# A change to a kernel

A Trainium2 kernel in raw Bass. Each change is traced through the code before it is run; then its result is given, and at the end why.

## The inputs

From the reference program:

~~~python
kernel_name = 'mk_seq_preln_d1_jaxref_r2_7df2fe'
_drawn_inputs = setup_inputs
def setup_inputs(seed: int=0):
    np.random.seed(seed)
    _w = jnp.asarray
    def _L0_attn_setup():
        import jax, jax.numpy as jnp
        import numpy as np
        from jax import lax
        N_EMBD = 512
        N_HEAD = 16
        HEAD_DIM = N_EMBD // N_HEAD
        EPS = 1e-06
        B, T = (4, 1024)
        def _feature_map(x):
            return jax.nn.elu(x) + 1.0
        key = jax.random.key(seed)
        ks = jax.random.split(key, 5)
        scale = 1.0 / np.sqrt(N_EMBD)
        return {'x': jax.random.normal(ks[0], (B, T, N_EMBD), jnp.float32), 'W_attn': jax.random.normal(ks[1], (N_EMBD, 3 * N_EMBD), jnp.float32) * scale, 'b_attn': jax.random.normal(ks[2], (3 * N_EMBD,), jnp.float32) * 0.01, 'W_proj': jax.random.normal(ks[3], (N_EMBD, N_EMBD), jnp.float32) * scale, 'b_proj': jax.random.normal(ks[4], (N_EMBD,), jnp.float32) * 0.01}
    _L0_attn_in = _L0_attn_setup()
    def _L0_ffn_setup():
        import jax, jax.numpy as jnp
        import numpy as np
        FP8_MAX = 448.0
        SCALE = 1.0
        _FP8_DTYPE = getattr(jnp, 'float8_e4m3fn', jnp.float16)
        def quantize_e4m3(t, scale):
            return jnp.clip(t / scale, -FP8_MAX, FP8_MAX).astype(_FP8_DTYPE)
        key = jax.random.key(seed)
        kx, kw = jax.random.split(key)
        B, N, C, F = (8, 2048, 512, 512)
        x = jax.random.normal(kx, (B, N, C), dtype=jnp.float32)
        weight = jax.random.normal(kw, (F, C), dtype=jnp.float32) * 0.02
        bias = jnp.zeros((F,), dtype=jnp.float32)
        return {'x': x, 'weight': weight, 'bias': bias}
    _L0_ffn_in = _L0_ffn_setup()
    _d = {'L0_attn_x': _L0_attn_in['x'], 'L0_attn_W_attn': _L0_attn_in['W_attn'], 'L0_attn_b_attn': _L0_attn_in['b_attn'], 'L0_attn_W_proj': _L0_attn_in['W_proj'], 'L0_attn_b_proj': _L0_attn_in['b_proj'], 'L0_ffn_weight': _L0_ffn_in['weight'], 'L0_ffn_bias': _L0_ffn_in['bias']}
    _x0 = _d['L0_attn_x']
    _d['L0_attn_x'] = jax.random.normal(jax.random.fold_in(jax.random.key(seed), 1), (8, 1024, 512), dtype=_x0.dtype)
    del _x0
    return _d
def setup_inputs(seed=0):
    import zlib
    import numpy as np
    out = dict(_drawn_inputs(seed))
    spreads = {'L0_ffn_bias': (0.0, 0.1)}
    factors = {'L0_attn_b_attn': 4.521, 'L0_attn_b_proj': 4.684}
    for name, (base, spread) in spreads.items():
        noise = np.random.default_rng([zlib.crc32(name.encode()), seed]).standard_normal(out[name].shape)
        drawn = base * np.exp(spread * noise) if base else spread * noise
        out[name] = jnp.asarray(drawn.astype(out[name].dtype))
    for name, factor in factors.items():
        out[name] = (out[name] * factor).astype(out[name].dtype)
    return out
~~~

## The kernel

This version passes the check below. Parts that the changes do not touch are left out, as marked.

~~~python
from contextlib import ExitStack
import concourse.bass as bass
from concourse import mybir
ALU = mybir.AluOpType
ACT = mybir.ActivationFunctionType
AX = mybir.AxisListType
F32 = mybir.dt.float32
F16 = mybir.dt.float16
BF16 = mybir.dt.bfloat16
F8 = mybir.dt.float8e4
I32 = mybir.dt.int32
I16 = mybir.dt.int16
D = 512
B = 8
T = 1024
P = 128
HALF = P // 2
W = 33
NT = B * T // P
NB = NT // 4
PER = T // P
LN_EPS = 1e-5
DEN_EPS = 1e-6
NX = 14
NR = 4
NV = 5
ORDER = (0, 4, 1, 5, 2, 6, 3, 7, 8, 9, 10, 11)
ORDER_0 = (0, 1, 2, 3, 4, 5, 6, 7, 8, 9, 10, 11)
FEATURES = (0, 4, 1, 5, 2, 6, 3, 7)
FEATURES_0 = (0, 1, 2, 3, 4, 5, 6, 7)
PIECES = ((0, 256), (256, 512), (512, 1024), (1024, 1536))
PARTS = ((0, 128), (128, 256), (256, 384), (384, 512), (512, 768), (768, 1024), (1024, 1280), (1280, 1536))
def qkv_count(j, i):
    return 12 * j + (ORDER if j else ORDER_0).index(i) + 1
def part_of(i):
    return [c > i * P for _, c in PARTS].index(True) if i < 8 else len(PARTS) - 1
def piece_of(col):
    return [c > col for _, c in PIECES].index(True)
def phi_count(j, i):
    return 8 * j + (FEATURES if j else FEATURES_0).index(i) + 1
def tail(n):
    return n >= NT - 4
def chunks(n):
    j, c = divmod(n, 4)
    if n < NT - 6:
        return [(j + 1, 3 * c), (j + 1, 3 * c + 1)], [(j + 1, 3 * c + 2)]
    if n == NT - 6:
        return [(NB - 1, 6), (NB - 1, 7)], []
    return [(NB - 1, 8 + n - (NT - 5))] if n < NT - 1 else [], []
def sides():
    return [(i, slice(i * D // 2, (i + 1) * D // 2)) for i in range(2)]
class Engine:
    def __init__(self, e):
        self.e = e
        self.seen = {}
    def wait_ge(self, sem, value):
        if self.seen.get(sem.name, 0) < value:
            self.e.wait_ge(sem, value)
            self.seen[sem.name] = value
def build(nc, x_d, wa_d, ba_d, wp_d, bp_d, wf_d, bf_d, out_d):
    ctx = ExitStack()
    with ctx:
        def sb(name, shape, dt):
            return ctx.enter_context(nc.sbuf_tensor(name, shape, dt))
        def psum(name):
            return ctx.enter_context(nc.psum_tensor(name, [P, 512], F32))
        def sem(name):
            return ctx.enter_context(nc.semaphore(f"s_{name}"))
# ... lines 69 to 105 left out
        R = [psum(f"R{i}") for i in range(NR)]
        S = ctx.enter_context(nc.psum_tensor("S", [P, 4, D], F32))
        Y = S[:, :, 4 * HALF:4 * HALF + 4 * W]
        UN = [wm[:, 7 * i + 4:7 * i + 5] for i in range(5)]
        UP = [wm[:, 7 * i + 5:7 * i + 6] for i in range(5)]
        UN_V, UN_P = wm[:, 41:42], wm[:, 42:43]
# ... lines 112 to 128 left out
        s_t1, s_qkv, s_score, s_ktr, s_delta = sem("t1"), sem("qkv"), sem("score"), sem("ktr"), sem("delta")
        s_av, s_ty, s_proj, s_ffn, s_t2, s_most = sem("av"), sem("ty"), sem("proj"), sem("ffn"), sem("t2"), sem("most")
        s_xth, s_size, s_wh, s_relu, s_whi = sem("xth"), sem("size"), sem("wh"), sem("relu"), sem("whi")
        s_xhi, s_ktok, s_q, s_wph, s_spread = sem("xhi"), sem("ktok"), sem("q"), sem("wph"), sem("spread")
# ... lines 133 to 144 left out
        def weights(first, end):
            third, at = divmod(first, D)
            return raw[:, third, :, at:at + end - first]
        def four(t):
            return t.rearrange("p (g m) -> p g m", g=4)
        def heads(t):
            return t.rearrange("p (h i) -> p h i", h=16)
        def scored(a):
            rows = half_rows(a)
            return S[rows, :, 0:4 * HALF].rearrange("p h (g t) -> p h g t", g=4)
        def causal_over(a):
            return causal[half_rows(a), :].unsqueeze(1).unsqueeze(1).broadcast_to([HALF, 4, 4, HALF])
        def parts(n):
            j, c = divmod(n, 4)
            return qk[j % 2], v1[:, n % NV, :, :, :], j, c
        def half_rows(a):
            return slice(a * HALF, (a + 1) * HALF)
        def tokens(n, a):
            c = n % 4
            return slice(c * P + a * HALF, c * P + (a + 1) * HALF), half_rows(a)
        block = ctx.enter_context(nc.Block())
        @block.tensor
        def _(e):
            pe = Engine(e)
            ring = {"n": 0, "free": [None] * NR}
            def take(key, freed, value):
                r = ring["n"] % NR
                ring["n"] += 1
                if ring["free"][r]:
                    pe.wait_ge(*ring["free"][r])
                ring["free"][r] = (freed, value)
                bank[key] = R[r]
                return R[r]
            def matmul(out, a, b, start, stop):
                return e.matmul(out, a, b, start=start, stop=stop, skip_group_check=True)
            def transposes(out, ins):
                for i, a in enumerate(ins):
                    last = e.transpose(out[:, i * P:(i + 1) * P], a, ident[:, :])
                return last
            def t1(m):
                out = take(("t1", m), s_xtl, m + 1)
                pe.wait_ge(s_ident, 2)
                pe.wait_ge(s_xn, m + 1)
                transposes(out, [xn[:, m % 2, k * P:(k + 1) * P] for k in range(4)]).then_inc(s_t1, 1)
            def warm(times):
                pe.wait_ge(s_ident, 2)
                for _ in range(times):
                    e.transpose(S[:, 0, 0:P], ident[:, :], ident[:, :])
            def most(i):
                out = take(("most", i), s_all, i + 1)
                pe.wait_ge(s_ident, 2)
                if i == 3:
                    pe.wait_ge(s_peak, 1)
                else:
                    pe.wait_ge(s_size, min(i, 3) + 1)
                matmul(out[:, 0:P], wm[:, 7 * i:7 * i + 1].broadcast_to([P, P]), ident[:, :], True, True).then_inc(s_most, 1)
            def proj_qkv(j, i):
                t = i - 8
                xh, xl = xt[j % 2][:, 0:4, :], xt[j % 2][:, 4:8, :]
                if i < 8:
                    out = take(("qkv", j, i), s_relu, phi_count(j, i))
                    for t in range(4):
                        if j:
                            pe.wait_ge(s_xt[t], 16 * j)
                    cols = slice(i * P, (i + 1) * P)
                    if i or j:
                        pe.wait_ge(s_wl, part_of(i) + 1)
                        mms = [(a[:, k, cols], b[:, k, :]) for k in range(4) for a, b in ((wh, xh), (wh, xl), (wl, xh))]
                    else:
                        pe.wait_ge(s_wh, 1)
                        pe.wait_ge(s_xth, 4)
                        mms = [(a[:, k, cols], b[:, k, :]) for a, b in ((wh, xh), (wh, xl), (wl, xh)) for k in range(4)]
                else:
                    out = take(("qkv", j, i), s_v, 4 * j + t + 1)
                    if j:
                        pe.wait_ge(s_xt[t], 16 * j)
                    pe.wait_ge(s_wl, len(PARTS))
                    cols = slice(t * P, (t + 1) * P)
                    mms = [(a[:, k, cols], b[:, k, 2 * D:]) for k in range(4)
                           for a, b in ((xh, wh), (xh, wl), (xl, wh))]
                for m, (a, b) in enumerate(mms):
                    if i == j == 0 and m == 4:
                        pe.wait_ge(s_xtl, 4)
                    if i == j == 0 and m == 8:
                        most(1)
                        pe.wait_ge(s_wl, 1)
                    mm = matmul(out[:, :], a, b, m == 0, m == 11)
                mm.then_inc(s_qkv, 1)
            def k_tokens():
                out = take("ktok", s_ktok, 1)
                for g in range(4):
                    pe.wait_ge(s_phi, phi_count(0, 4 + g))
                transposes(out, [qk[0][:, 4 + g, 0:P] for g in range(4)]).then_inc(s_ktr, 1)
            def update(n):
                src, v, j, c = parts(n)
                passes = n % PER < PER - 1
                out = [take(("delta", n, 0), s_mid, n + 1)]
                if passes:
                    out.append(take(("delta", n, 1), s_state, n + 2))
                pe.wait_ge(s_ktok, n + 1)
                pe.wait_ge(s_v, n + 1)
                for g in range(4):
                    for a in range(len(out)):
                        rows = tokens(n, a)[1]
                        for h in range(4):
                            at = 4 * g + h
                            mm = matmul(out[a][32 * h:32 * h + 32, g * W:(g + 1) * W],
                                        ktok[rows, n % 2, 32 * at:32 * at + 32], v[rows, a, at, :], True, True)
                mm.then_inc(s_delta, 1)
            def scores(n):
                src, v, j, c = parts(n)
                if n:
                    pe.wait_ge(s_y, n)
                for g in range(4):
                    pe.wait_ge(s_phi, phi_count(j, g))
                    pe.wait_ge(s_phi, phi_count(j, 4 + g))
                    for a in range(2):
                        cols, out = tokens(n, a)
                        for h in range(4):
                            rows = slice(32 * h, 32 * h + 32)
                            mm = matmul(S[out, h, g * HALF:(g + 1) * HALF], src[rows, 4 + g, cols], src[rows, g, cols],
                                        True, True)
                mm.then_inc(s_score, 1)
            def values(n):
                src, v, j, c = parts(n)
                pe.wait_ge(s_smd, n + 1)
                pe.wait_ge(s_q, n + 1)
                pe.wait_ge(s_v, n + 1)
                pe.wait_ge(s_spread, n + 1)
                pe.wait_ge(s_near, n + 1)
                for g in range(4):
                    for h in range(4):
                        for i in range(4):
                            a, b = divmod(i, 2)
                            at = g * HALF + 32 * b
                            mm = matmul(Y[32 * i:32 * i + 32, h, g * W:(g + 1) * W], sm[:, h, a, at:at + 32],
                                        v[:, a, 4 * g + h, :], True, True)
                mm.then_inc(s_av, 1)
            def t_y(n):
                out = take(("ty", n), s_ytl, n - NT + 5)
                pe.wait_ge(s_y, n + 1)
                transposes(out, [y[:, h * P:(h + 1) * P] for h in range(4)]).then_inc(s_ty, 1)
            def proj(n, first=0, end=12):
                out = take(("proj", n), s_x1, n + 1) if first == 0 else bank["proj", n]
                pe.wait_ge(s_wpl, 1)
                if tail(n):
                    pe.wait_ge(s_yth, n - NT + 5)
                else:
                    pe.wait_ge(s_yt[n % 2], 16 * (n // 2 + 1))
                mms = [(a + h, b, h) for a, b in ((0, wph), (0, wpl), (4, wph)) for h in range(4)]
                for i, (k, b, h) in list(enumerate(mms))[first:end]:
                    if tail(n) and i == 8:
                        pe.wait_ge(s_ytl, n - NT + 5)
                    mm = matmul(out[:, :], yt[:, n % 2, k, :], b[:, h, :], i == 0, i == 11)
                if end == 12:
                    mm.then_inc(s_proj, 1)
            def last_proj():
                n = NT - 1
                pe.wait_ge(s_yth, 4)
                for side, cols in sides():
                    out = take(("proj", n, side), s_x1, NT + side)
                    for i, (k, b, h) in enumerate([(a + h, b, h) for a, b in ((0, wph), (0, wpl), (4, wph)) for h in range(4)]):
                        if i == 8:
                            pe.wait_ge(s_ytl, 4)
                        mm = matmul(out[:, 0:D // 2], yt[:, n % 2, k, :], b[:, h, cols], i == 0, i == 11)
                    mm.then_inc(s_proj, 1)
            def last_t2():
                n = NT - 1
                for side, cols in sides():
                    out = take(("t2", n, side), s_x28, NT + side)
                    pe.wait_ge(*((s_x2r, 1) if side else (s_x2, NT)))
                    transposes(out, [x2[:, n % 2, k * P:(k + 1) * P] for k in (2 * side, 2 * side + 1)]).then_inc(s_t2, 1)
            def last_ffn():
                n = NT - 1
                out = [take(("ffn", n, 0), s_o16, NT), take(("ffn", n, 1), s_o16r, 1)]
                for half_k in range(2):
                    pe.wait_ge(s_x2d, half_k + 1)
                    for side, cols in sides():
                        for k in (2 * half_k, 2 * half_k + 1):
                            mm = matmul(out[side][:, 0:D // 2], x2t[:, n % 2, k, :], wft[:, k, cols], k == 0, k == 3)
                        if half_k:
                            mm.then_inc(s_ffn, 1)
            def t2(n):
                if n >= NT - 2:
                    out = take(("t2", n), s_x28, n + 1)
                    pe.wait_ge(s_x2, n + 1)
                    transposes(out, [x2[:, n % 2, k * P:(k + 1) * P] for k in range(4)]).then_inc(s_t2, 1)
            def ffn(n):
                out = take(("ffn", n), s_o16, n + 1)
                pe.wait_ge(s_wft, 64)
                if n >= NT - 2:
                    pe.wait_ge(s_x2b, n + 1)
                else:
                    pe.wait_ge(s_x2t[n % 2], 16 * (n // 2 + 1))
                for k in range(4):
                    mm = matmul(out[:, :], x2t[:, n % 2, k, :], wft[:, k, :], k == 0, k == 3)
                mm.then_inc(s_ffn, 1)
            def ahead(made):
                for j, s in made:
                    proj_qkv(j, ORDER[s])
            warm(16)
            t1(0)
            t1(1)
            warm(3)
            t1(2)
            most(0)
            t1(3)
            warm(4)
            for i in range(12):
                proj_qkv(0, i)
                if i in (1, 4, 11):
                    most((1, 4, 11).index(i) + 2)
                if i == 9:
                    k_tokens()
            update(0)
            for n in range(NT + 2):
                if n < NT:
                    if not tail(n):
                        scores(n)
                    ahead(chunks(n)[0])
                    if tail(n - 1):
                        t_y(n - 1)
                    if n:
                        ahead(chunks(n)[1])
                    if n == NT - 1:
                        proj(n - 1, 0, 4)
                    values(n)
                    if n == 0:
                        ahead(chunks(n)[1])
                if n == NT - 1:
                    proj(n - 1, 4, 12)
                    t_y(n)
                elif n == NT:
                    last_proj()
                elif 1 <= n < NT:
                    proj(n - 1)
                if n + 1 < NT and tail(n + 1):
                    update(n + 1)
                    scores(n + 1)
                if n == NT:
                    ffn(n - 3)
                    t2(n - 2)
                    pe.wait_ge(s_y, NT)
                    warm(8)
                    last_t2()
                    ffn(n - 2)
                    last_ffn()
                elif n == 3:
                    ffn(0)
                    ffn(1)
                elif 4 <= n < NT - 1:
                    ffn(n - 2)
                if n + 1 < NT and not tail(n + 1):
                    update(n + 1)
        @block.scalar
        def _(e):
            act = Engine(e)
            def copy(out, in_, **more):
                return e.activation(out, in_, ACT.Copy, **more)
            def phi(j, i):
                dst = qk[j % 2]
                u = phi_count(j, i) - 1
                act.wait_ge(s_qkv, qkv_count(j, i))
                act.wait_ge(s_bqk, 16)
                if j >= 2:
                    act.wait_ge(s_av, 4 * j - 4)
                e.activation(dst[:, i, :], bank["qkv", j, i][:, :], ACT.Exp, scale=UN[piece_of(i * P)], bias=bqk[:, i:i + 1])
                if u >= 2:
                    act.wait_ge(s_phi, u - 1)
                e.activation(rel[:, u % 2, :], bank["qkv", j, i][:, :], ACT.Relu, scale=UN[piece_of(i * P)],
                             bias=bqk[:, i:i + 1]).then_inc(s_relu, 1)
            def attn_size(i):
                cols = slice(*PIECES[i])
                act.wait_ge(s_wa[i], 16)
                e.activation(wl[:, :, cols].bitcast(BF16), weights(*PIECES[i]), ACT.Abs,
                             accum_out=wm[:, 7 * i:7 * i + 1]).then_inc(s_size, 1)
            def proj_size():
                act.wait_ge(s_wp, 64)
                e.activation(wpl[:, :, :].bitcast(BF16), raw_p, ACT.Abs, accum_out=wm[:, 28:29]).then_inc(s_size, 1)
            def attn_weight(i):
                piece = piece_of(PARTS[i][0])
                act.wait_ge(s_up, piece + 1)
                copy(wh[:, :, slice(*PARTS[i])], weights(*PARTS[i]), scale=UP[piece]).then_inc(s_wh, 1)
            def proj_weight():
                act.wait_ge(s_up, 5)
                copy(wph[:, :, :], raw_p, scale=UP[4]).then_inc(s_wph, 1)
            def ffn_half():
                act.wait_ge(s_wl, part_of(7) + 1)
                act.wait_ge(s_wfc, 4)
                copy(w_hi, w_f, scale=0.5, saturate=False).then_inc(s_whi, 1)
            def ln1_parts(m):
                act.wait_ge(s_xn, m + 1)
                if m >= 8:
                    act.wait_ge(s_xt[m % 4], 16 * (m // 4 - 1))
                copy(xnhl[:, m % 4, 0, :], xn[:, m % 2, :]).then_inc(s_xhi, 1)
            def k_tokens(n):
                dst = ktok[:, n % 2, :]
                if n == 0:
                    act.wait_ge(s_ktr, 1)
                    copy(dst, bank["ktok"][:, :]).then_inc(s_ktok, 1)
                    return
                act.wait_ge(s_kt[n % 2], 16 * ((n + 1) // 2))
                if n >= 2:
                    act.wait_ge(s_delta, n - 1)
                words = dst.bitcast(I16).rearrange("p (d w) -> p w d", w=2)
                for w in range(2):
                    made = copy(words[:, w, :], kt[:, n % 2, 4 * w:4 * w + 4, :].rearrange("p g d -> p (g d)"))
                made.then_inc(s_ktok, 1)
            def queries(n):
                src, v, j, c = parts(n)
                for g in range(4):
                    act.wait_ge(s_phi, phi_count(j, g))
                act.wait_ge(s_wl, len(PARTS))
                if n:
                    act.wait_ge(s_av, n)
                for a in range(2):
                    for p in range(2):
                        q = src[half_rows(p), 0:4, tokens(n, a)[0]].unsqueeze(1).broadcast_to([HALF, 2, 4, HALF])
                        dst = sm[half_rows(1 - a), 2 * p:2 * p + 2, a, :].rearrange("p h (g t) -> p h g t", g=4)
                        made = copy(dst, q)
                made.then_inc(s_q, 1)
            def spread(n):
                v = v1[:, n % NV, :, :, :].rearrange("p a (g h) w -> p a g h w", g=4)
                act.wait_ge(s_one, 2)
                if n >= NV:
                    act.wait_ge(s_av, n - NV + 1)
                for a in range(2):
                    act.wait_ge(*((s_mid, n + 1) if a else (s_state, n + 1)))
                    held = mid if a else state[:, n % 2, :]
                    for h in range(2 * a, 4):
                        at, rows = HALF * (1 - a) + 32 * (h % 2), slice(32 * h, 32 * h + 32)
                        made = copy(v[at:at + 32, a, :, h, :], held[rows, :].rearrange("p (g w) -> p g w", g=4))
                made.then_inc(s_spread, 1)
            def t2(n):
                i = n % 2
                if n >= NT - 2:
                    act.wait_ge(s_t2, n - NT + 3)
                    act.wait_ge(s_x2b, n)
                    copy(x28[:, :], bank["t2", n][:, :], saturate=False).then_inc(s_x28, 1)
                    act.wait_ge(s_x28, n + 1)
                    act.wait_ge(s_ffn, n - 1)
                    copy(x2t[:, i, :, :], four(x28[:, :])).then_inc(s_x2b, 1)
                    return
                act.wait_ge(s_x2, n + 1)
                if n:
                    act.wait_ge(s_x2b, n)
                copy(x28[:, :], x2[:, i, :], saturate=False).then_inc(s_x28, 1)
                act.wait_ge(s_x28, n + 1)
                if n >= 2:
                    act.wait_ge(s_x2t[i], 16 * (n // 2))
                copy(x2b[:, i, :], x28[:, :]).then_inc(s_x2b, 1)
            def last_t2():
                n = NT - 1
                for side, cols in sides():
                    act.wait_ge(s_t2, 2 + side)
                    act.wait_ge(s_x2b, n)
                    copy(x28[:, cols], bank["t2", n, side][:, 0:D // 2], saturate=False).then_inc(s_x28, 1)
            def last_ffn():
                n = NT - 1
                act.wait_ge(s_ffn, NT)
                act.wait_ge(s_res, n - 1)
                copy(o16[:, n % 2, 0:D // 2], bank["ffn", n, 0][:, 0:D // 2]).then_inc(s_o16, 1)
            def values(n):
                if not tail(n):
                    act.wait_ge(s_y, n + 1)
                    if n >= 2:
                        act.wait_ge(s_yt[n % 2], 16 * (n // 2))
                    copy(yhl[:, n % 2, 0, :], y[:, :]).then_inc(s_yh, 1)
            def t_y(n):
                act.wait_ge(s_ty, n - NT + 5)
                act.wait_ge(s_proj, n - 1)
                copy(yt[:, n % 2, 0:4, :], four(bank["ty", n][:, :])).then_inc(s_yth, 1)
            def ffn(n):
                act.wait_ge(s_ffn, n + 1)
                if n >= 2:
                    act.wait_ge(s_res, n - 1)
                copy(o16[:, n % 2, :], bank["ffn", n][:, :]).then_inc(s_o16, 1)
            def ahead(made):
                for j, s in made:
                    if s < 8:
                        phi(j, ORDER[s])
            def t1(m):
                act.wait_ge(s_t1, m + 1)
                copy(xt[0][:, 0:4, m * P:(m + 1) * P], four(bank["t1", m][:, :])).then_inc(s_xth, 1)
            t1(0)
            t1(1)
            attn_size(0)
            t1(2)
            t1(3)
            attn_weight(0)
            attn_weight(1)
            attn_size(1)
            attn_size(2)
            attn_weight(2)
            attn_weight(3)
            phi(0, 0)
            attn_weight(4)
            phi(0, 1)
            attn_weight(5)
            ln1_parts(4)
            phi(0, 2)
            ln1_parts(5)
            phi(0, 3)
            attn_weight(6)
            phi(0, 4)
            attn_weight(7)
            phi(0, 5)
            ln1_parts(6)
            phi(0, 6)
            ln1_parts(7)
            phi(0, 7)
            queries(0)
            k_tokens(0)
            proj_size()
            ffn_half()
            for n in range(NT + 2):
                j, c = divmod(n, 4)
                if n < NT:
                    if n == 0:
                        spread(n)
                    if n >= 2 and not tail(n):
                        t2(n - 2)
                    if n == 0:
                        ahead(chunks(n)[0][:1])
                        proj_weight()
                        ahead(chunks(n)[0][1:])
                        k_tokens(n + 1)
                        ahead(chunks(n)[1])
                        values(n)
                        queries(n + 1)
                        ln1_parts(n + 8)
                    else:
                        ahead(chunks(n)[0])
                    if tail(n - 1):
                        t_y(n - 1)
                        ffn(n - 3)
                    if tail(n):
                        t2(n - 2)
                    if n:
                        if n + 1 < NT:
                            k_tokens(n + 1)
                        ahead(chunks(n)[1])
                        if n + 8 < NT:
                            ln1_parts(n + 8)
                        if n + 1 < NT:
                            queries(n + 1)
                        values(n)
                if n == NT - 1:
                    t_y(n)
                if n == NT:
                    t2(n - 2)
                    last_t2()
                if n + 1 < NT and tail(n + 1):
                    spread(n + 1)
                if n == 3:
                    ffn(0)
                    ffn(1)
                elif 4 <= n <= NT and not (n < NT - 1 and tail(n)):
                    ffn(n - 2)
                if n == NT:
                    last_ffn()
                if n + 1 < NT and not tail(n + 1):
                    spread(n + 1)
        @block.vector
        def _(e):
            dve = Engine(e)
            def stats(src, row, s_bn, s_var, n):
                e.bn_stats(row[:, 0:6], src).then_inc(s_bn, 1)
                dve.wait_ge(s_bn, 2 * n + 1)
                e.bn_aggr(row[:, 6:8], row[:, 0:6]).then_inc(s_bn, 1)
                dve.wait_ge(s_bn, 2 * n + 2)
                e.tensor_scalar(row[:, 8:9], row[:, 6:7], -1.0, None, ALU.mult)
                e.tensor_scalar(row[:, 9:10], row[:, 7:8], LN_EPS, None, ALU.add).then_inc(s_var, 1)
            def ln1(m):
                dve.wait_ge(s_x[m % NX], 16 * (m // NX + 1))
                if m >= 4:
                    dve.wait_ge(s_xn, m - 3)
                stats(xs[:, m % NX, :], st1[:, m % 4, :], s_bn1, s_var1, m)
            def phi(j, i):
                u = phi_count(j, i)
                dve.wait_ge(s_relu, u)
                e.scalar_tensor_tensor(qk[j % 2][:, i, :], qk[j % 2][:, i, :], 1.0, rel[:, (u - 1) % 2, :],
                                       ALU.min, ALU.add).then_inc(s_phi, 1)
            def v_out(j, t):
                dve.wait_ge(s_qkv, qkv_count(j, 8 + t))
                dve.wait_ge(s_bv, 1)
                n = 4 * j + t
                dve.wait_ge(s_one, 2)
                if n >= NV:
                    dve.wait_ge(s_av, n - NV + 1)
                for a in range(2):
                    rows = half_rows(a)
                    made = e.scalar_tensor_tensor(v1[rows, n % NV, a, :, 0:32], heads(bank["qkv", j, 8 + t][rows, :]),
                                                  UN_V[rows], heads(bv[rows, :]), ALU.mult, ALU.add)
                made.then_inc(s_v, 1)
            def scores(n):
                dve.wait_ge(s_score, n + 1)
                dve.wait_ge(s_causal, 3)
                if n:
                    dve.wait_ge(s_av, n)
                for a in range(2):
                    dst = sm[half_rows(a), :, a, :].rearrange("p h (g t) -> p h g t", g=4)
                    made = e.tensor_tensor(dst, scored(a), causal_over(a), ALU.mult)
                made.then_inc(s_smd, 1)
            def no_state():
                e.memset(state[:, 0, :], 0.0).then_inc(s_state, 1)
            def update(n):
                dve.wait_ge(s_delta, n + 1)
                dve.wait_ge(s_state, n + 1)
                dve.wait_ge(s_spread, n)
                dve.wait_ge(s_near, n)
                e.tensor_tensor(mid[:, :], bank["delta", n, 0][:, 0:4 * W], state[:, n % 2, :], ALU.add).then_inc(s_mid, 1)
                if n % PER < PER - 1:
                    dve.wait_ge(s_mid, n + 1)
                    e.tensor_tensor(state[:, (n + 1) % 2, :], bank["delta", n, 1][:, 0:4 * W], mid[:, :],
                                    ALU.add).then_inc(s_state, 1)
                elif n + 1 < NT:
                    e.memset(state[:, (n + 1) % 2, :], 0.0).then_inc(s_state, 1)
            def values(n):
                out = Y.rearrange("p h (g w) -> p h g w", w=W)
                inv = den[:, :].rearrange("p (h g) -> p h g", h=4).unsqueeze(3)
                dve.wait_ge(s_av, n + 1)
                dve.wait_ge(s_y, n)
                e.tensor_scalar(inv, out[:, :, :, 32:33], DEN_EPS, None, ALU.add).then_inc(s_den, 1)
                dve.wait_ge(s_den, n + 1)
                e.reciprocal(den[:, :], den[:, :]).then_inc(s_dinv, 1)
                dve.wait_ge(s_dinv, n + 1)
                if tail(n - 1):
                    dve.wait_ge(s_ty, n - NT + 4)
                elif n:
                    dve.wait_ge(s_yl, n)
                    dve.wait_ge(s_yh, n)
                dst = y[:, :].rearrange("p (h g i) -> p h g i", h=4, g=4)
                e.tensor_tensor(dst, out[:, :, :, 0:32], inv.broadcast_to([P, 4, 4, 32]), ALU.mult).then_inc(s_y, 1)
            def t_y(n):
                dve.wait_ge(s_yth, n - NT + 5)
                e.tensor_tensor(yt[:, n % 2, 4:8, :], four(bank["ty", n][:, :]), yt[:, n % 2, 0:4, :],
                                ALU.subtract).then_inc(s_ytl, 1)
            def proj(n):
                x = xs[:, n % NX, :]
                dve.wait_ge(s_proj, n + 1)
                dve.wait_ge(s_xb, n + 1)
                e.scalar_tensor_tensor(x, bank["proj", n][:, :], UN_P, x, ALU.mult, ALU.add).then_inc(s_x1, 1)
            def ln2(n):
                dve.wait_ge(s_x1, n + 1)
                if n >= 4:
                    dve.wait_ge(s_x2, n - 3)
                stats(xs[:, n % NX, :], st2[:, n % 4, :], s_bn2, s_var2, n)
            def last_proj():
                n = NT - 1
                x, row = xs[:, n % NX, :], st2[:, n % 4, :]
                dve.wait_ge(s_xb, n + 1)
                for side, cols in sides():
                    dve.wait_ge(s_proj, NT + side)
                    e.scalar_tensor_tensor(x[:, cols], bank["proj", n, side][:, 0:D // 2], UN_P, x[:, cols],
                                           ALU.mult, ALU.add).then_inc(s_x1, 1)
                    dve.wait_ge(s_x1, NT + side)
                    e.bn_stats(bn[:, 6 * side:6 * side + 6], x[:, cols]).then_inc(s_bn2, 1)
                dve.wait_ge(s_x2, n - 3)
                dve.wait_ge(s_bn2, 2 * n + 2)
                e.bn_aggr(row[:, 6:8], bn[:, :]).then_inc(s_bn2, 1)
                dve.wait_ge(s_bn2, 2 * n + 3)
                e.tensor_scalar(row[:, 8:9], row[:, 6:7], -1.0, None, ALU.mult).then_inc(s_bn2, 1)
                e.tensor_scalar(row[:, 9:10], row[:, 7:8], LN_EPS, None, ALU.add).then_inc(s_var2, 1)
            def last_norm():
                n = NT - 1
                row = st2[:, n % 4, :]
                cols = sides()[1][1]
                dve.wait_ge(s_bn2, 2 * n + 4)
                dve.wait_ge(s_rs2, NT)
                dve.wait_ge(s_x28, n - 1)
                e.tensor_scalar(x2[:, n % 2, cols], xs[:, n % NX, cols], row[:, 8:9], row[:, 10:11],
                                ALU.add, ALU.mult).then_inc(s_x2r, 1)
            def last_t2():
                n = NT - 1
                dve.wait_ge(s_ffn, n - 1)
                for side, cols in sides():
                    dve.wait_ge(s_x28, NT + side)
                    e.tensor_copy(x2t[:, n % 2, 2 * side:2 * side + 2, :],
                                  x28[:, cols].rearrange("p (g m) -> p g m", g=2)).then_inc(s_x2d, 1)
            def last_ffn():
                n = NT - 1
                x, cols = xs[:, n % NX, :], sides()[1][1]
                dve.wait_ge(s_ffn, NT + 1)
                e.tensor_copy(o16[:, n % 2, cols], bank["ffn", n, 1][:, 0:D // 2]).then_inc(s_o16r, 1)
                dve.wait_ge(s_o16r, 1)
                dve.wait_ge(s_x1b, NT + 1)
                e.tensor_tensor(x[:, cols], o16[:, n % 2, cols], x[:, cols], ALU.add).then_inc(s_res, 1)
            def ffn(n):
                x = xs[:, n % NX, :]
                dve.wait_ge(s_o16, n + 1)
                dve.wait_ge(s_x1b, n + 1)
                e.tensor_tensor(x, o16[:, n % 2, :], x, ALU.add).then_inc(s_res, 1)
            def ahead(made):
                for j, s in made:
                    if s < 8:
                        phi(j, ORDER[s])
                    else:
                        v_out(j, s - 8)
            def peak(src, dst, axes):
                return e.tensor_reduce(dst, src, axes, ALU.max, apply_absolute_value=True)
            def pow2(dst, src):
                return e.tensor_scalar(dst.bitcast(I32), src.bitcast(I32), 0x7F800000, None, ALU.bitwise_and)
            def scale(i):
                at = 7 * i
                dve.wait_ge(s_most, i + 1)
                e.tensor_reduce(wm[:, at + 1:at + 2], bank["most", i][:, 0:P], AX.X, ALU.max).then_inc(s_all, 1)
                dve.wait_ge(s_all, i + 1)
                e.tensor_scalar(wm[:, at + 2:at + 3], wm[:, at + 1:at + 2], 2.0 ** -80, 2.0 ** 80,
                                ALU.max, ALU.min).then_inc(s_range, 1)
                dve.wait_ge(s_range, 3 * i + 1)
                pow2(wm[:, at + 3:at + 4], wm[:, at + 2:at + 3]).then_inc(s_range, 1)
                dve.wait_ge(s_range, 3 * i + 2)
                e.tensor_scalar(wm[:, at + 4:at + 5], wm[:, at + 3:at + 4], 2.0 ** (-13 if i == 3 else -14), None,
                                ALU.mult).then_inc(s_range, 1)
                dve.wait_ge(s_range, 3 * i + 3)
                e.reciprocal(wm[:, at + 5:at + 6], wm[:, at + 4:at + 5]).then_inc(s_up, 1)
            def v_peak():
                dve.wait_ge(s_wa[3], 16)
                peak(raw[:, 2, :, :], wm[:, 21:22], AX.XY).then_inc(s_peak, 1)
            def t1_parts(m):
                cols = slice(m * P, (m + 1) * P)
                dve.wait_ge(s_xth, m + 1)
                e.tensor_tensor(xt[0][:, 4:8, cols], four(bank["t1", m][:, :]), xt[0][:, 0:4, cols],
                                ALU.subtract).then_inc(s_xtl, 1)
            def attn_weight(i):
                dve.wait_ge(s_wh, i + 1)
                cols = slice(*PARTS[i])
                e.scalar_tensor_tensor(wl[:, :, cols], weights(*PARTS[i]), UP[piece_of(PARTS[i][0])], wh[:, :, cols],
                                       ALU.mult, ALU.subtract).then_inc(s_wl, 1)
            def v_scale():
                dve.wait_ge(s_bva, 16)
                dve.wait_ge(s_up, 4)
                peak(bv[:, :], wm[:, 36:37], AX.X).then_inc(s_vs, 1)
                dve.wait_ge(s_vs, 1)
                e.scalar_tensor_tensor(wm[:, 37:38], wm[:, 24:25], 2.0 * D, wm[:, 36:37],
                                       ALU.mult, ALU.add).then_inc(s_vs, 1)
                dve.wait_ge(s_vs, 2)
                pow2(wm[:, 38:39], wm[:, 37:38]).then_inc(s_vs, 1)
                dve.wait_ge(s_vs, 3)
                e.tensor_scalar(wm[:, 39:40], wm[:, 38:39], 2.0 ** -14, None, ALU.mult).then_inc(s_vs, 1)
                dve.wait_ge(s_vs, 4)
                e.reciprocal(wm[:, 40:41], wm[:, 39:40]).then_inc(s_vs, 1)
                dve.wait_ge(s_vs, 5)
                e.tensor_tensor(UN_V, UN[3], wm[:, 40:41], ALU.mult)
                e.tensor_scalar(bv[:, :], bv[:, :], wm[:, 40:41], None, ALU.mult).then_inc(s_bv, 1)
            def proj_scale():
                scale(4)
                dve.wait_ge(s_up, 5)
                e.tensor_tensor(UN_P, UN[4], wm[:, 39:40], ALU.mult)
            def proj_weight():
                dve.wait_ge(s_wph, 1)
                e.scalar_tensor_tensor(wpl[:, :, :], raw_p, UP[4], wph[:, :, :],
                                       ALU.mult, ALU.subtract).then_inc(s_wpl, 1)
            def ffn_low():
                dve.wait_ge(s_wfc, 4)
                e.tensor_scalar(w_lo, w_f, 240.0, -240.0, ALU.min, ALU.max, saturate=False).then_inc(s_wfd, 1)
            def ffn_high():
                dve.wait_ge(s_whi, 1)
                dve.wait_ge(s_wfd, 1)
                e.scalar_tensor_tensor(w_hi, w_hi, 2.0, w_lo, ALU.mult, ALU.subtract, saturate=False).then_inc(s_wfd, 1)
            def ffn_round():
                dve.wait_ge(s_wfd, 2)
                e.tensor_scalar(w_hi, w_hi, 1.5 * 2.0 ** 23, -1.5 * 2.0 ** 23, ALU.add, ALU.add,
                                saturate=False).then_inc(s_wfd, 1)
            e.memset(pair[:, :], 0.0).then_inc(s_pair, 1)
            dve.wait_ge(s_pair, 1)
            for h in range(2):
                e.memset(pair[32 * h:32 * h + 32, h:h + 1], 1.0).then_inc(s_pair, 1)
            no_state()
            for m in range(4):
                ln1(m)
            t1_parts(0)
            t1_parts(1)
            scale(0)
            t1_parts(2)
            t1_parts(3)
            attn_weight(0)
            attn_weight(1)
            scale(1)
            attn_weight(2)
            attn_weight(3)
            scale(2)
            phi(0, 0)
            ln1(4)
            attn_weight(4)
            ln1(5)
            phi(0, 1)
            v_peak()
            attn_weight(5)
            phi(0, 2)
            scale(3)
            phi(0, 3)
            ln1(6)
            attn_weight(6)
            phi(0, 4)
            attn_weight(7)
            ln1(7)
            phi(0, 5)
            phi(0, 6)
            v_scale()
            phi(0, 7)
            v_out(0, 0)
            v_out(0, 1)
            ffn_low()
            v_out(0, 2)
            v_out(0, 3)
            update(0)
            proj_scale()
            for n in range(NT + 2):
                if n < NT:
                    if n == 1:
                        ahead(chunks(0)[1])
                    if not tail(n):
                        scores(n)
                    if n == 1:
                        proj_weight()
                    if n + 8 < NT:
                        ln1(n + 8)
                    if n == 1:
                        ffn_high()
                    if n == 2:
                        ffn_round()
                    if tail(n - 1):
                        t_y(n - 1)
                        if n == NT - 1:
                            ln2(n - 2)
                        values(n)
                    ahead(chunks(n)[0])
                    if n:
                        ahead(chunks(n)[1])
                    if tail(n - 1):
                        if n < NT - 1:
                            ffn(n - 3)
                    else:
                        values(n)
                if 1 <= n < NT:
                    proj(n - 1)
                if n == NT - 1:
                    ffn(n - 3)
                    t_y(n)
                if 1 <= n < NT and n != NT - 2:
                    ln2(n - 1)
                if n == NT:
                    last_proj()
                if n + 1 < NT:
                    update(n + 1)
                    if tail(n + 1):
                        scores(n + 1)
                if n == NT:
                    last_norm()
                    ffn(n - 3)
                    last_t2()
                    ffn(n - 2)
                    last_ffn()
                elif n == 3:
                    ffn(0)
                    ffn(1)
                elif 4 <= n < NT - 4:
                    ffn(n - 2)
        @block.gpsimd
        def _(e):
            pool = Engine(e)
            def norm(dst, src, row, s_rs, s_done, n):
                e.tensor_tensor(row[:, 10:11], row[:, 9:10], half[:, :], ALU.pow).then_inc(s_rs, 1)
                pool.wait_ge(s_rs, n + 1)
                return e.tensor_scalar(dst, src, row[:, 8:9], row[:, 10:11], ALU.add, ALU.mult).then_inc(s_done, 1)
            def ln1(m):
                pool.wait_ge(s_var1, m + 1)
                pool.wait_ge(s_half, 1)
                if 2 <= m < 6:
                    pool.wait_ge(s_t1, m - 1)
                elif m >= 6:
                    pool.wait_ge(s_xlo, m - 5)
                norm(xn[:, m % 2, :], xs[:, m % NX, :], st1[:, m % 4, :], s_rs1, s_xn, m)
            def spread(n):
                v = v1[:, n % NV, :, :, :].rearrange("p a (g h) w -> p a g h w", g=4)
                pool.wait_ge(s_pair, 3)
                pool.wait_ge(s_one, 2)
                if n >= NV:
                    pool.wait_ge(s_av, n - NV + 1)
                pool.wait_ge(s_mid, n + 1)
                held = mid[0:HALF, :].rearrange("p (g w) -> p g w", g=4).unsqueeze(2).broadcast_to([HALF, 4, 2, W])
                rows = pair[:, :].unsqueeze(1).unsqueeze(3).broadcast_to([HALF, 4, 2, W])
                e.tensor_tensor(v[0:HALF, 1, :, 0:2, :], held, rows, ALU.mult).then_inc(s_near, 1)
            def k_split(n):
                src, v, j, c = parts(n)
                for g in range(4):
                    pool.wait_ge(s_phi, phi_count(j, 4 + g))
                if n >= 3:
                    pool.wait_ge(s_kt[n % 2], 16 * ((n - 1) // 2))
                words = src[:, 4:8, c * P:(c + 1) * P].bitcast(I16).rearrange("p g (t w) -> p w g t", w=2)
                for w in range(2):
                    made = e.tensor_copy(khl[:, n % 2, w, :].rearrange("p (g t) -> p g t", g=4), words[:, w, :, :])
                made.then_inc(s_khl, 1)
            def ln1_parts(m):
                pool.wait_ge(s_xhi, m - 3)
                if m >= 8:
                    pool.wait_ge(s_xt[m % 4], 16 * (m // 4 - 1))
                e.tensor_tensor(xnhl[:, m % 4, 1, :], xn[:, m % 2, :], xnhl[:, m % 4, 0, :],
                                ALU.subtract).then_inc(s_xlo, 1)
            def ffn_sum(f):
                pool.wait_ge(s_wfd, 3)
                e.tensor_tensor(w_b[:, f, :], w_hi[:, f, :], w_lo[:, f, :], ALU.add).then_inc(s_wfs, 1)
            def add_bp(m):
                x = xs[:, m % NX, :]
                pool.wait_ge(s_xn, m + 1)
                pool.wait_ge(s_bias, 32)
                e.tensor_tensor(x, x, bp[:, :], ALU.add).then_inc(s_xb, 1)
            def values(n):
                if not tail(n):
                    pool.wait_ge(s_yh, n + 1)
                    if n >= 2:
                        pool.wait_ge(s_yt[n % 2], 16 * (n // 2))
                    e.tensor_tensor(yhl[:, n % 2, 1, :], y[:, :], yhl[:, n % 2, 0, :], ALU.subtract).then_inc(s_yl, 1)
            def proj(n):
                x = xs[:, n % NX, :]
                pool.wait_ge(s_var2, n + 1)
                if n >= 2:
                    pool.wait_ge(s_x28, n - 1)
                norm(x2[:, n % 2, :], x, st2[:, n % 4, :], s_rs2, s_x2, n)
            def add_bf(n):
                x = xs[:, n % NX, :]
                pool.wait_ge(s_x2, n + 1)
                e.tensor_tensor(x, x, bf[:, :], ALU.add).then_inc(s_x1b, 1)
# ... lines 970 to 983 left out
            def last_ffn():
                n = NT - 1
                x, cols = xs[:, n % NX, :], sides()[0][1]
                pool.wait_ge(s_o16, NT)
                pool.wait_ge(s_x1b, NT)
                e.tensor_tensor(x[:, cols], o16[:, n % 2, cols], x[:, cols], ALU.add).then_inc(s_resl, 1)
# ... lines 990 to 1025 left out
            for n in range(NT + 1):
                if n < NT:
                    if n + 8 < NT:
                        ln1(n + 8)
                    if n == 0:
                        spread(n + 1)
                        values(n)
                    elif n < 8:
                        add_bp(n)
                    elif n < 16:
                        add_bp(2 * n - 8)
                        add_bp(2 * n - 7)
                    elif n + 8 < NT:
                        add_bp(n + 8)
                    if n % 4 == 3 and n + 8 < NT:
                        ln1_parts(n + 8)
                    if n + 2 < NT:
                        k_split(n + 2)
                    if n % 4 < 3 and n + 8 < NT:
                        ln1_parts(n + 8)
                    if n == 2:
# ... lines 1047 to 1050 left out
                if n == NT:
                    last_norm()
                    last_ffn()
                elif n == NT - 2:
                    spread(n + 1)
                    proj(n - 1)
                elif n >= 1:
                    proj(n - 1)
                if 1 <= n < NT - 2:
# ... lines 1060 to 1065 left out
        def _(e):
            sp = Engine(e)
            def load_x(m):
                if m >= NX:
                    sp.wait_ge(s_out[m % NX], 16 * (m // NX))
                elif m >= NX - 4:
                    sp.wait_ge(s_wpl, 1)
                e.dma_start(xs[:, m % NX, :], x_d[m * P:(m + 1) * P, :]).then_inc(s_x[m % NX], 16)
            def t1(m):
                j, t = divmod(m, 4)
                sp.wait_ge(s_xlo, m - 3)
                if j >= 2:
                    sp.wait_ge(s_qkv, qkv_count(j - 2, 8 + t))
                e.dma_start(xt[j % 2][:, :, t * P:(t + 1) * P], xnhl[:, t, :, :].rearrange("p a n -> p (a n)"),
                            transpose=True).then_inc(s_xt[t], 16)
            def t_y(n):
                if not tail(n):
                    sp.wait_ge(s_yl, n + 1)
                    if n >= 2:
                        sp.wait_ge(s_proj, n - 1)
                    e.dma_start(yt[:, n % 2, :, :], yhl[:, n % 2, :, :].rearrange("p a n -> p (a n)"),
                                transpose=True).then_inc(s_yt[n % 2], 16)
            def t_k(n):
                sp.wait_ge(s_khl, n)
                if n >= 3:
                    sp.wait_ge(s_ktok, n - 1)
                e.dma_start(kt[:, n % 2, :, :], khl[:, n % 2, :, :].rearrange("p a n -> p (a n)"),
                            transpose=True).then_inc(s_kt[n % 2], 16)
            def t_wf(f):
                sp.wait_ge(s_wfs, f + 1)
                e.dma_start(wft[:, :, f * P:(f + 1) * P], w_b[:, f, :], transpose=True).then_inc(s_wft, 16)
            def t2(n):
                if n < NT - 2:
                    sp.wait_ge(s_x2b, n + 1)
                    if n >= 2:
                        sp.wait_ge(s_ffn, n - 1)
                    e.dma_start(x2t[:, n % 2, :, :], x2b[:, n % 2, :], transpose=True).then_inc(s_x2t[n % 2], 16)
            def attn_weight(i):
                e.dma_start(weights(*PIECES[i]),
                            wa_d[:, slice(*PIECES[i])].rearrange("(k p) n -> p k n", p=P)).then_inc(s_wa[i], 16)
# ... lines 1106 to 1130 left out
            for n in range(NT + 2):
# ... lines 1132 to 1138 left out
                if n == 0:
                    t_y(n)
                if n % 4 == 3 and n + 8 < NT:
                    t1(n + 8)
                if n + 2 < NT:
                    t_k(n + 2)
                if n % 4 < 3 and n + 8 < NT:
                    t1(n + 8)
                if n == 1:
                    t_y(n)
                if n == 5:
                    load_x(n + 9)
                if n != 4 and n + 10 < NT:
                    load_x(n + 10)
                if n == 2:
# ... lines 1154 to 1157 left out
                if n == NT + 1:
                    m = n - 2
                    for side, cols in sides():
                        sp.wait_ge(*((s_res, NT) if side else (s_resl, 1)))
                        e.dma_start(out_d[m * P:(m + 1) * P, cols], xs[:, m % NX, cols]).then_inc(s_out[m % NX], 16)
                elif n >= 4:
                    first = 0 if n == 4 else n - 2 if n <= NT - 4 else n - 3
                    end = n - 1 if n < NT - 4 or n == NT else n - 2
                    for m in range(first, end):
                        sp.wait_ge(s_res, m + 1)
# ... lines 1168 to 1170 left out
_INS = ["L0_attn_x", "L0_attn_W_attn", "L0_attn_b_attn", "L0_attn_W_proj", "L0_attn_b_proj", "L0_ffn_weight",
        "L0_ffn_bias"]
def kernel(**inputs):
# ... lines 1174 to 1178 left out
    for name in _INS:
# ... lines 1180 to 1183 left out
        args.append(nc.dram_tensor(f"in_{name}", a.shape, mybir.dt.from_np(a.dtype), kind="ExternalInput").ap())
    args.append(nc.dram_tensor("out_0", (B * T, D), F32, kind="ExternalOutput").ap())
# ... lines 1186 to 1189 left out
~~~

## The check

Each version is built for the chip and then run in the instruction-level simulator with its race detector on. The run must end, and the outputs must be finite and agree with the reference within bounds. A version can fail by a data race, a semaphore race, a deadlock, NaN or inf, wrong values, a read of memory that it has not written, or a refusal by the build. The simulator fills memory that was never written with NaN and refuses most reads of bytes that still belong to an earlier tile. The race detector takes semaphore waits and drains, with what follows from them, as order. Queue order serves between TensorE's matmuls and transposes, except in the row-tile case below; on another engine it does not order a compute instruction's write after an earlier compute instruction's read, whatever the distance. It also counts as data races, when nothing orders them, two engines on one PSUM bank and 32-partition quadrant, reads included; two matmuls from different row tiles of one tiling mode into one bank and quadrant; and two Pool instructions in which different Q7 cores both read or both write the same 16 partitions, the cores being counted from each operand's start partition. A wait on an engine's compute instruction covers its earlier compute instructions. Most reads of SBUF or PSUM bytes last written under another tensor's name are refused, padding included.

## Change 1, to the kernel above

~~~diff
--- before.py
+++ after.py
@@ -354,7 +354,7 @@
                 proj_qkv(0, i)
                 if i in (1, 4, 11):
                     most((1, 4, 11).index(i) + 2)
-                if i == 9:
+                if i == 10:
                     k_tokens()
             update(0)
             for n in range(NT + 2):
@@ -378,6 +378,8 @@
                     last_proj()
                 elif 1 <= n < NT:
                     proj(n - 1)
+                if n < NT - 2 and tail(n + 1):
+                    ffn(n - 2)
                 if n + 1 < NT and tail(n + 1):
                     update(n + 1)
                     scores(n + 1)
@@ -392,7 +394,7 @@
                 elif n == 3:
                     ffn(0)
                     ffn(1)
-                elif 4 <= n < NT - 1:
+                elif n >= 4 and not tail(n + 1) or n == NT - 2:
                     ffn(n - 2)
                 if n + 1 < NT and not tail(n + 1):
                     update(n + 1)
@@ -576,8 +578,11 @@
                     else:
                         ahead(chunks(n)[0])
                     if tail(n - 1):
+                        if n < NT - 1:
+                            ffn(n - 3)
                         t_y(n - 1)
-                        ffn(n - 3)
+                        if n == NT - 1:
+                            ffn(n - 3)
                     if tail(n):
                         t2(n - 2)
                     if n:
@@ -846,8 +851,8 @@
             phi(0, 7)
             v_out(0, 0)
             v_out(0, 1)
+            v_out(0, 2)
             ffn_low()
-            v_out(0, 2)
             v_out(0, 3)
             update(0)
             proj_scale()
~~~

### Trace

1. The hunks in order.
 - Prologue, tensor queue: `k_tokens()` moves from after `proj_qkv(0, 9)` to after `proj_qkv(0, 10)`. Touches two banks of ring R and `s_ktr`.
 - Main loop, tensor queue: `ffn(n - 2)` is added ahead of `update(n + 1)` for n = 59, 60, 61.
 - Same loop: the old late `ffn(n - 2)` now runs for n = 4..58 and n = 62.
 - Scalar queue: for n = 61, 62, `ffn(n - 3)` goes ahead of `t_y(n - 1)`; n = 63 keeps its order. Touches `o16`, `yt`, `s_o16`, `s_yth`.
 - Vector queue: `v_out(0, 2)` goes ahead of `ffn_low()`.

2. Prologue ring (NR = 4). Takes 15 to 23 are now qkv7→R3, qkv8→R0, qkv9→R1, qkv10→R2, ktok→R3, qkv11→R0, most4→R1, delta(0,0)→R2, delta(0,1)→R3. qkv10 waits for qkv6's release, `s_relu` 7; ktok waits for 8. delta(0,0) waits `s_v` 3 and delta(0,1) waits `s_ktok` 1. Each release comes from the bank's last reader, so reuse is ordered. The number of takes is unchanged and the ring realigns.

3. Can the prologue lock? qkv10 needs only `s_relu` 7. `k_tokens` needs `s_phi` 8, made by the vector `phi(0, 7)`, which precedes every `v_out`. qkv11 needs `s_v` 1 from `v_out(0, 0)`, which needs `s_qkv` 9. `v_out(0, 2)` needs `s_qkv` 11, sent before `k_tokens`. The scalar `k_tokens(0)` then gets `s_ktr` 1, so `proj_size` and most(4) follow. No cycle.

4. `ffn_low` moved: its wait `dve.wait_ge(s_wfc, 4)` goes with it. Its result is consumed under `dve.wait_ge(s_wfd, 1)` at n = 1. Only a wait on `s_v` 3 loses it as an earlier instruction; the tensor queue's waits on that value lead to PSUM writes, and `s_wpl` still follows it. The declarations of `w_f` and `w_lo` are left out; nothing printed overwrites `w_lo` in between.

5. Is each FFN issued once? With NT = 64: n = 3 gives 0 and 1; 4..58 gives 2..56; 59, 60, 61 give 57, 58, 59; 62 gives 60; 64 gives 61 and 62, then `last_ffn`. At n = 63 and 65 `tail(n + 1)` is true, so the changed `elif` is false. Scalar: 57 at n = 59, 58 at 61, 59 at 62, 60 and 61 at 63. Order stays ascending, so `s_ffn` and `s_o16` counts hold.

6. Tail ring, from a0 = qkv(15,8): a1 proj58, a2 ffn57, a3 and a4 delta60, a5 qkv(15,9), a6 proj59, a7 ffn58, a8 and a9 delta61, a10 qkv(15,10), a11 ty60, a12 proj60, a13 ffn59, a14 and a15 delta62, a16 qkv(15,11), a17 ty61, a18 proj61, a19 delta63, a20 ffn60. update(63) takes one bank since 63 % 8 = 7. From a20 the old alignment returns.

7. n = 59: ffn57 waits `s_mid` 60 from update(59), and `s_x2t[1]`. That transfer needs scalar `t2(57)`, the first call of n = 59, fed by Pool `proj(57)` and vector `ln2(57)` of n = 58. None needs delta60. delta60's banks wait `s_state` 61 and `s_v` 61, both available.

8. n = 60: ffn58 waits `s_mid` 61 and `t2(58)`; ahead of it the scalar queue has `spread(60)` and `ffn(57)`, fed by update(60) and ffn57, both issued. proj59 waits `s_o16` 58, already ahead. delta61 waits `s_state` 62 and `s_v` 62, from earlier vector work.

9. n = 61: ty60 reuses ffn58's bank, so it waits `s_o16` 59. Would the scalar queue sit in `t_y(60)` on `s_ty` 1 first? The swap answers: `ffn(58)` comes first, with `s_ffn` 59 and `s_res` 57 both met. proj60 gets `s_yth` 1; ffn59 waits `s_state` 63 and `t2(59)`, which follows `t_y(60)`. delta62 waits `s_v` 63 and `s_ytl` 1, both available.

10. n = 62: ty61 waits `s_o16` 60, given by scalar `ffn(59)`, again first. proj61 waits `s_mid` 63, delta63 `s_state` 64, ffn60 `s_v` 64; all precede. n = 63 is as before: ty62 waits `s_ytl` 2.

11. Could the sync queue hold back an x2 transfer? Its loop head is left out. The printed store of tile 57 at n = 59 needs ffn57, so `t2(57)` is issued by then. `t_k(62)` needs `s_ktok` 61 (update 59) and `t_k(63)` needs `s_ktok` 62 (update 60); neither needs a delta placed after its FFN.

12. Races: `o16` is guarded by `act.wait_ge(s_res, n - 1)`, `yt` by `act.wait_ge(s_proj, n - 1)`, `x2t` by `sp.wait_ge(s_ffn, n - 1)`. The Trainium skill makes two engines on one PSUM bank and quadrant an error; every new bank handover goes through the previous reader's semaphore. Row-tiled delta writes also meet other matmuls only after that round trip.

13. Weighing: a reorder with consistent waits. The riskiest access is ty60 into ffn58's bank, closed by scalar `ffn(n - 3)` before `t_y(n - 1)`. The forecast is a pass; the leftover risk is in the unprinted sync and Pool lines.

Verdict before the run: it passes the check (chance of passing: 92 in 100).

### Result

The version passed the check.

## Why change 1 passed

A near version deadlocked:

~~~text
DeadlockException: Deadlock detected!
simulate(): machine quiescent with 14 timeline(s) still parked — deadlock:
  Core 0: ACT waits for PE, PE waits for ACT.
  Core 0: ACT is stuck at I-15190 (EventSemaphore, just before kernel.py:405): s_ty (Sem154) is 0 and must be >= 1. PE I-12234 (Matmult, kernel.py:182) would add 1, but comes 3 instructions after I-12231, where PE is stuck; 3 more instructions would add to it.
  Core 0: PE is stuck at I-12231 (Matmult, kernel.py:182): s_o16 (Sem173) is 58 and must be >= 59. ACT I-15194 (Activation, kernel.py:405) would add 1, but comes 3 instructions after I-15190, where ACT is stuck; 5 more instructions would add to it.
[cut]
~~~

From that version to this one:

~~~diff
--- before.py
+++ after.py
@@ -579,6 +579,9 @@
                         ahead(chunks(n)[0])
                     if tail(n - 1):
+                        if n < NT - 1:
+                            ffn(n - 3)
                         t_y(n - 1)
-                        ffn(n - 3)
+                        if n == NT - 1:
+                            ffn(n - 3)
                     if tail(n):
                         t2(n - 2)
~~~

The riskiest spot is the tensor queue at n = 61. With `ffn(n - 2)` moved ahead of `update(n + 1)`, `t_y(60)` is the fourth take after `ffn(58)`: delta61 takes two banks, qkv(15,10) the third. With `NR = 4` it gets `ffn(58)`'s bank, so by `ring["free"][r] = (freed, value)` its transposes wait for `s_o16` 59. Only scalar `ffn(58)` adds that.

The scalar branch `if n < NT - 1: ffn(n - 3)` now issues `ffn(58)` before `t_y(60)`. Its waits are already satisfiable: `s_ffn` 59 from the tensor `ffn(58)` of n = 60, and `s_res` 57 from vector `ffn(56)`. At n = 62 the pattern repeats: `t_y(61)` gets `ffn(59)`'s bank, needs `s_o16` 60, and scalar `ffn(59)` comes first.

The near version calls `t_y(n - 1)` first. Its message shows the cycle: ACT stuck on `s_ty` 0, needing 1; PE stuck on `s_o16` 58, needing 59; the ACT instruction that would add it, I-15194, lies behind I-15190. The rule comes from the code (ring and in-order queues) and the message.

At n = 63 `t_y(62)` takes the bank of `t_y(61)`, freed by `s_ytl` 2, so FFN order does not matter to that bank.

On a chip. No chip run of this version is shown, and a pass in the simulator leaves that open.

The trace in hindsight. Step 9 decided it: it derived `s_o16` 59 for ty60 and asked whether the scalar queue would sit on `s_ty` 1, the very pair in the near version's message.

Step 11's parentheses, "`s_ktok` 61 (update 59)" and "`s_ktok` 62 (update 60)", hold through the scalar queue's order. By their own waits `k_tokens(60)` and `k_tokens(61)` need, of the updates, only `s_delta` 59 and 60, from update(58) and update(59). But `spread(59)` and `spread(60)` stand ahead of them in that queue and wait for `s_mid` 60 and 61, from update(59) and update(60).

Step 4 leaves open how `w_f` and `w_lo` are declared, and step 11 the sync loop's left-out head; the pass settles both for the simulator only.

To carry over. When a matmul's ring take is moved in a tensor queue, recount which later take inherits its bank, and check that the engine that frees that bank issues the freeing instruction before it waits on the inheritor's result.
